# A change to a kernel

A Trainium2 kernel in Tile for eight cores. Each change is traced through the code before it is run; then its result is given, and at the end why.

## The inputs

From the reference program:

~~~python
kernel_name = 'mk_macaron_d1_jaxref_r8_251d3d'
~~~

The reference program's inputs, by name, type and shape, before any split over the cores:

~~~text
L0_attn_x: bfloat16 [4, 1024, 128]
L0_attn_w_attn: bfloat16 [384, 128]
L0_attn_b_attn: bfloat16 [384]
L0_attn_la_attn: bfloat16 [32, 128]
L0_attn_lb_attn: bfloat16 [384, 32]
L0_attn_w_proj: bfloat16 [128, 128]
L0_attn_b_proj: bfloat16 [128]
L0_attn_la_proj: bfloat16 [32, 128]
L0_attn_lb_proj: bfloat16 [128, 32]
L0_ffn_wg_red: bfloat16 [16, 128]
L0_ffn_wg: bfloat16 [8, 16]
L0_ffn_w1: bfloat16 [8, 128, 512]
L0_ffn_b1: bfloat16 [8, 512]
L0_ffn_w2: bfloat16 [8, 512, 128]
L0_ffn_b2: bfloat16 [8, 128]
~~~

## The kernel

This version passes the check below.

~~~python
import numpy as np
from concourse import mybir, bass
import concourse.replica_groups as rg
from concourse.libnrt import PhysicalAddress
BF = mybir.dt.bfloat16
F32 = mybir.dt.float32
I32 = mybir.dt.int32
AF = mybir.ActivationFunctionType
OP = mybir.AluOpType
AX = mybir.AxisListType
POOL = mybir.EngineType.Pool
PE = mybir.EngineType.PE
ACT = mybir.EngineType.Activation
NE = 8
SC = 1.0 / np.sqrt(8.0)
def input_shard_spec():
    return {"L0_attn_x": (("core_a", "core_b"), None, None)}
def _route(arm, rank):
    base = arm.logical - arm.logical % 8
    ph = rg.logical_to_physical_core_id(base + rank, arm.node_id_4)
    pa = PhysicalAddress.from_phys(ph, node_id=arm.node_id_4)
    return dict(pid=pa.pnc, routing_id=pa.rid, dma_engine_mask=rg.get_dma_mask_from_physical(int(arm) % 128, ph))
def kernel(tc, ins, outs):
    nc = tc.nc
    I = {k.replace("L0_", ""): v for k, v in ins.items()}
    with (
        tc.sbuf_pool(name="cst", bufs=1) as cst,
        tc.sbuf_pool(name="wk", bufs=2) as wk,
        tc.sbuf_pool(name="pp", bufs=10) as pp,
        tc.psum_pool(name="psS", bufs=2) as psS,
        tc.psum_pool(name="psY", bufs=2) as psY,
        tc.psum_pool(name="psM", bufs=2) as psM,
    ):
        def mf32(nm):
            return psM.tile([128, 512], F32, name=nm, tag="M")
        def mbf(nm):
            return psM.tile([128, 1024], BF, name=nm, tag="M")
        identf = cst.tile([128, 128], F32, name="identf")
        nc.gpsimd.memset(identf[:], 1.0)
        nc.gpsimd.affine_select(out=identf[:], in_=identf[:], pattern=[[1, 128]], base=0, channel_multiplier=-1, compare_op=OP.is_equal, fill=0.0)
        ident = cst.tile([128, 128], BF, name="ident")
        nc.gpsimd.tensor_copy(ident[:], identf[:])
        Tb = cst.tile([128, 128], BF, name="Tb")
        nc.gpsimd.affine_select(out=Tb[:], in_=identf[:], pattern=[[0, 128]], base=-127, channel_multiplier=1, compare_op=OP.not_equal, fill=-1.0)
        mhalf = cst.tile([128, 2], F32, name="mhalf")
        nc.vector.memset(mhalf[:], -0.5)
        zz = cst.tile([128, 512], BF, name="zz")
        nc.vector.memset(zz[:], 0.0)
        pid = nc.sync.partition_id()
        par = nc.sync.snap(pid % 2)
        xb = cst.tile([128, 4, 128], BF, name="xb")
        xv = I["attn_x"][0].rearrange("(t i two) c -> i t two c", two=2, i=128)
        w1s = cst.tile([128, NE, 512], BF, name="w1s")
        w1p = cst.tile([128, NE, 512], BF, name="w1p")
        w2s = cst.tile([128, NE, 4, 128], BF, name="w2s")
        wgr = cst.tile([16, 128], BF, name="wgr")
        wgs = cst.tile([NE, 16], BF, name="wgs")
        b2s = cst.tile([NE, 128], BF, name="b2s")
        def ldw1(eng, e):
            eng.dma_start(out=w1s[:, e:e + 2], in_=I["ffn_w1"][e:e + 2].rearrange("e c h -> c e h"))
        nc.sync.dma_start(out=xb[:, 0:2], in_=xv[:, 0:2, bass.ds(par, 1), :])
        ldw1(nc.scalar, 0)
        nc.scalar.dma_start(out=wgs[:], in_=I["ffn_wg"][:, :])
        nc.scalar.dma_start(out=wgr[:], in_=I["ffn_wg_red"][:, :])
        nc.sync.dma_start(out=xb[:, 2:4], in_=xv[:, 2:4, bass.ds(par, 1), :])
        for e in range(2, NE, 2):
            ldw1(nc.sync, e)
        for e in range(0, NE, 2):
            nc.sync.dma_start(out=w2s[:, e:e + 2], in_=I["ffn_w2"][e:e + 2].rearrange("e (p j) c -> p e (j c)", p=128).rearrange("p e (j c) -> p e j c", c=128))
        misc = np.zeros((128, 4 + 32 + 2), np.float32)
        for j in range(4):
            misc[:, j] = (np.arange(128) // 8) % 4 == j
        misc[:, 4:36] = np.tile(np.arange(8, 0, -1), 4)[None, :]
        misc[:, 36:38] = 1.0
        misc[1, 36] = 0.0
        misc_d = nc.inline_tensor(misc, "c_misc")
        misc = cst.tile([128, 36], F32, name="misc")
        wat = cst.tile([128, 3, 128], BF, name="wat")
        lbt = cst.tile([128, 3, 32], BF, name="lbt")
        la = cst.tile([32, 128], BF, name="la")
        wpt = cst.tile([128, 128], BF, name="wpt")
        lbp = cst.tile([128, 32], BF, name="lbp")
        lap = cst.tile([32, 128], BF, name="lap")
        bat = cst.tile([1, 384], BF, name="bat")
        bpr = cst.tile([1, 128], BF, name="bpr")
        v0 = cst.tile([128, 1], F32, name="v0")
        nc.gpsimd.dma_start(out=w1p[127:128], in_=I["ffn_b1"][:, :].unsqueeze(0))
        nc.gpsimd.dma_start(out=misc[:], in_=misc_d[:, 0:36])
        nc.gpsimd.dma_start(out=b2s[:], in_=I["ffn_b2"][:, :])
        nc.gpsimd.dma_start(out=la[:], in_=I["attn_la_attn"][:, :])
        nc.gpsimd.dma_start(out=bat[:], in_=I["attn_b_attn"][:].unsqueeze(0))
        nc.gpsimd.dma_start(out=lap[:], in_=I["attn_la_proj"][:, :])
        nc.gpsimd.dma_start(out=bpr[:], in_=I["attn_b_proj"][:].unsqueeze(0))
        nc.sync.dma_start(out=wat[:], in_=I["attn_w_attn"].rearrange("(a p) c -> p a c", p=128))
        nc.sync.dma_start(out=lbt[:], in_=I["attn_lb_attn"].rearrange("(a p) c -> p a c", p=128))
        nc.sync.dma_start(out=wpt[:], in_=I["attn_w_proj"][:, :])
        nc.sync.dma_start(out=lbp[:], in_=I["attn_lb_proj"][:, :])
        nc.sync.dma_start(out=v0[:], in_=misc_d[:, 36:38][:, bass.ds(par, 1)])
        onesb = cst.tile([1, 128], BF, name="onesb")
        nc.vector.memset(onesb[:], 1.0)
        xnf = []
        for a in range(4):
            t_ = cst.tile([128, 2, 128], BF, name=f"xnf{a}")
            nc.vector.memset(t_[:, :, 127:128], 1.0)
            xnf.append(t_)
        rev = misc[:, 4:36].rearrange("p (t e) -> p t e", t=4)
        vs = cst.tile([128, 8, 16, 9], BF, name="vs")
        nc.vector.memset(vs[:], 1.0)
        xpeer = cst.tile([128, 520], BF, name="xpeer")
        nc.vector.memset(xpeer[:], 0)
        gath = cst.tile([128, 4, 4, 2, 128], BF, name="gath")
        nc.vector.memset(gath[:], 0)
        nc.scalar.preload_act_table(AF.Gelu)
        pz = psM.tile([128, 512], F32, name="pz", tag="M")
        for _ in range(9):
            nc.tensor.matmul(pz[:], lhsT=zz[:, 0:128], rhs=zz[:], start=True, stop=True, skip_group_check=True)
        def warm(n):
            for _ in range(n):
                nc.tensor.matmul(pz[:], lhsT=zz[:, 0:128], rhs=zz[:], start=True, stop=True, skip_group_check=True)
        def w1prep(e):
            pu = psS.tile([128, 2, 512], F32, name="puw", tag="S")
            for k in range(2):
                nc.tensor.matmul(pu[:, k], lhsT=Tb[:], rhs=w1s[:, e + k], start=True, stop=True, skip_group_check=True)
            nc.scalar.activation(w1p[0:127, e:e + 2], pu[0:127], AF.Copy)
        wc = cst.tile([128, 8], F32, name="wc")
        def gate_w():
            wsq = cst.tile([NE, 16], F32, name="wsq")
            nc.vector.tensor_mul(wsq[:], wgs[:], wgs[:])
            wss = cst.tile([NE, 1], F32, name="wss")
            nc.vector.tensor_reduce(out=wss[:], in_=wsq[:], axis=AX.X, op=OP.add)
            nc.vector.tensor_scalar_max(wss[:], wss[:], 1e-8)
            nc.gpsimd.tensor_tensor(out=wss[:], in0=wss[:], in1=mhalf[0:NE, 0:1], op=OP.pow)
            wrs = wss[:]
            wrm = cst.tile([16, 1], F32, name="wrm")
            nc.vector.tensor_reduce(out=wrm[:], in_=wgr[:], axis=AX.X, op=OP.add)
            nc.vector.tensor_scalar_mul(wrm[:], wrm[:], 1.0 / 128)
            wgrf = cst.tile([16, 128], F32, name="wgrf")
            nc.vector.tensor_scalar(out=wgrf[:], in0=wgr[:], scalar1=wrm[:], scalar2=None, op0=OP.subtract)
            wgf = cst.tile([NE, 16], F32, name="wgf")
            nc.vector.tensor_scalar_mul(wgf[:], wgs[:], wrs)
            yield
            psw = mf32("psw")
            nc.tensor.transpose(psw[0:16, 0:8], wgf[:], identf[0:8, 0:8])
            wgT = cst.tile([16, 8], F32, name="wgT")
            nc.vector.tensor_copy(wgT[:], psw[0:16, 0:8])
            yield
            nc.tensor.matmul(psw[:, 8:16], lhsT=wgrf[:], rhs=wgT[:], start=True, stop=True)
            nc.vector.tensor_copy(wc[:], psw[:, 8:16])
        def ln(xf, h, nm, dst, ncol, res, gap=0):
            st = wk.tile([128, 2, 6], F32, name="st" + nm)
            mv = wk.tile([128, 2, 2], F32, name="mv" + nm)
            for k in range(2):
                nc.vector.bn_stats(out=st[:, k], in_=xf[:, 2 * h + k])
                nc.vector.bn_aggr(out=mv[:, k], in_=st[:, k])
            yt = wk.tile([128, 2], F32, name="rs" + nm)
            nc.gpsimd.tensor_scalar(out=yt[:], in0=mv[:, :, 1], scalar1=1e-5, scalar2=None, op0=OP.add)
            nc.gpsimd.tensor_tensor(out=yt[:], in0=yt[:], in1=mhalf[:], op=OP.pow)
            y = yt[:]
            for k in range(2):
                nc.vector.tensor_scalar(out=dst[:, k, 0:ncol], in0=xf[:, 2 * h + k, 0:ncol], scalar1=mv[:, k, 0:1], scalar2=y[:, k:k + 1], op0=OP.subtract, op1=OP.mult)
            res["rs"] = y
            for _ in range(gap):
                yield
            ptr = mbf("ptr")
            for k in range(2):
                nc.tensor.transpose(ptr[:, 128 * k:128 * k + 128], dst[:, k], ident[:])
            xnT = wk.tile([128, 256], BF, name="xnT" + nm)
            nc.vector.tensor_copy(xnT[:], ptr[:, 0:256])
            res["xnT"] = xnT
        def gating(xf, ts, nm, bf, rss, ress):
            n = len(ts)
            xTs = []
            for a in range(0, n, 2):
                pt = mbf("ptx") if bf else mf32("ptx")
                for k in range(2):
                    nc.tensor.transpose(pt[:, 128 * k:128 * k + 128], xf[:, ts[a + k]], (ident if bf else identf)[:])
                xT = wk.tile([128, 256], F32, name=f"xT{a}" + nm)
                nc.vector.tensor_copy(xT[:], pt[:, 0:256])
                xTs.append(xT)
            yield
            plg = mf32("plg")
            for a in range(n):
                nc.tensor.matmul(plg[:, 8 * a:8 * a + 8], lhsT=xTs[a // 2][:, 128 * (a % 2):128 * (a % 2) + 128], rhs=wc[:], start=True, stop=True, skip_group_check=True)
            pl = plg[:, 0:8 * n].rearrange("p (t e) -> p t e", t=n)
            bc = [128, n, NE]
            mx = wk.tile([128, n], F32, name="mx" + nm)
            nc.vector.tensor_reduce(out=mx[:], in_=pl, axis=AX.X, op=OP.max)
            d = wk.tile(bc, F32, name="d" + nm)
            nc.vector.tensor_sub(d[:], pl, mx[:].unsqueeze(2).to_broadcast(bc))
            eq = wk.tile(bc, F32, name="eq" + nm)
            nc.vector.scalar_tensor_tensor(out=eq[:], in0=d[:], scalar=0.0, in1=rev[:, 0:n], op0=OP.is_equal, op1=OP.mult)
            ds = wk.tile(bc, F32, name="ds" + nm)
            for a, rs in enumerate(r_["rs"] for r_ in rss):
                nc.vector.tensor_mul(ds[:, 2 * a:2 * a + 2], d[:, 2 * a:2 * a + 2], rs.unsqueeze(2).to_broadcast([128, 2, NE]))
            m2 = wk.tile([128, n], F32, name="m2" + nm)
            nc.vector.tensor_reduce(out=m2[:], in_=eq[:], axis=AX.X, op=OP.max)
            oh = wk.tile(bc, BF, name="oh" + nm)
            nc.vector.tensor_tensor(out=oh[:], in0=eq[:], in1=m2[:].unsqueeze(2).to_broadcast(bc), op=OP.is_equal)
            yield
            yield
            th = wk.tile(bc, F32, name="th" + nm)
            nc.scalar.activation(th[:], ds[:], AF.Tanh, scale=0.5)
            pot = mbf("pot")
            for a in range(n):
                nc.tensor.transpose(pot[0:8, 128 * a:128 * a + 128], oh[:, a], ident[:])
            ohT = wk.tile([8, 128 * n], BF, name="ohT" + nm)
            nc.vector.tensor_copy(ohT[:], pot[0:8, 0:128 * n])
            nc.vector.tensor_scalar(out=th[:], in0=th[:], scalar1=-1.0, scalar2=1.0, op0=OP.mult, op1=OP.add)
            nc.vector.reciprocal(th[:], th[:])
            sm = wk.tile([128, n], F32, name="sm" + nm)
            nc.vector.tensor_reduce(out=sm[:], in_=th[:], axis=AX.X, op=OP.add)
            nc.vector.tensor_scalar(out=sm[:], in0=sm[:], scalar1=4.0, scalar2=-16.0, op0=OP.mult, op1=OP.add)
            nc.vector.reciprocal(sm[:], sm[:])
            fac = wk.tile(bc, F32, name="fac" + nm)
            nc.vector.tensor_mul(fac[:], oh[:], sm[:].unsqueeze(2).to_broadcast(bc))
            yield
            pb = mf32("pb")
            acc = wk.tile([128, n, 128], F32, name="acc" + nm)
            for a in range(n):
                nc.tensor.matmul(pb[:, 128 * a:128 * a + 128], lhsT=ohT[:, 128 * a:128 * a + 128], rhs=b2s[:], start=True, stop=True, skip_group_check=True)
            for a in range(n):
                nc.vector.scalar_tensor_tensor(out=acc[:, a], in0=pb[:, 128 * a:128 * a + 128], scalar=sm[:, a:a + 1], in1=xf[:, ts[a]], op0=OP.mult, op1=OP.add)
            for a, res in enumerate(ress):
                res["acc"] = acc[:, 2 * a:2 * a + 2]
                res["fac"] = fac[:, 2 * a:2 * a + 2]
        def ffn_main(res, xo_of, hook):
            hhs = {}
            def up(e):
                pu = psS.tile([128, 2, 512], F32, name="pu", tag="S")
                for jj in range(4):
                    nc.tensor.matmul(pu[:, jj // 2, 256 * (jj % 2):256 * (jj % 2) + 256], lhsT=w1p[:, e].rearrange("c (p j) -> c j p", j=4)[:, jj], rhs=res["xnT"][:], start=True, stop=True, skip_group_check=True)
                hh = wk.tile([128, 4, 256], BF, name="hh", tag="hh", bufs=4)
                nc.scalar.activation(hh[:], pu[:].rearrange("p a (b c) -> p (a b) c", b=2), AF.Gelu)
                hhs[e] = hh
            up(0)
            pend = []
            for e in range(NE):
                if e + 1 < NE:
                    up(e + 1)
                hh = hhs[e]
                po = psY.tile([128, 2, 128], F32, name="po", tag="Y")
                for k in range(2):
                    for jj in range(4):
                        nc.tensor.matmul(po[:, k], lhsT=hh[:, jj, 128 * k:128 * k + 128], rhs=w2s[:, e, jj], start=(jj == 0), stop=(jj == 3), skip_group_check=True)
                    pend.append((e, k, po))
                hook(e)
                if "fac" in res:
                    for e_, k, po_ in pend:
                        fac, acc = res["fac"], res["acc"]
                        nc.vector.scalar_tensor_tensor(out=acc[:, k] if e_ < NE - 1 else xo_of(k), in0=po_[:, k], scalar=fac[:, k, e_:e_ + 1], in1=acc[:, k], op0=OP.mult, op1=OP.add)
                    pend = []
        def fold(wsrc, n, lbsrc, lasrc, dst):
            ptr = mbf("ptrw")
            for a in range(n):
                nc.tensor.transpose(ptr[0:32, 128 * a:128 * a + 128], lbsrc[:, a], ident[:])
            lbT = wk.tile([32, 384], BF, name="lbT")
            nc.scalar.activation(lbT[:, 0:128 * n], ptr[0:32, 0:128 * n], AF.Copy, scale=0.5)
            yield
            pf = mf32("pf")
            for a in range(n):
                nc.tensor.matmul(pf[:, 128 * a:128 * a + 128], lhsT=wsrc[:, a], rhs=ident[:], start=True, stop=False, skip_group_check=True)
                nc.tensor.matmul(pf[:, 128 * a:128 * a + 128], lhsT=lasrc[:], rhs=lbT[:, 128 * a:128 * a + 128], start=False, stop=True, skip_group_check=True)
            nc.scalar.activation(dst, pf[:, 0:128 * n], AF.Copy)
        AT = cst.tile([128, 384], BF, name="AT")
        PT = cst.tile([128, 128], BF, name="PT")
        bqc = cst.tile([128, 2], F32, name="bqc")
        bbc = cst.tile([128, 128], F32, name="bbc")
        def attn_prep():
            yield from fold(wat, 3, lbt, la, AT[:])
            yield
            yield from fold(wpt[:].unsqueeze(1), 1, lbp[:].unsqueeze(1), lap, PT[:])
            yield
            pbq = mf32("pbq")
            for a, s in enumerate((0, 256)):
                nc.tensor.matmul(pbq[:, a:a + 1], lhsT=bat[:, s:s + 128], rhs=onesb[:, 0:1], start=True, stop=True, skip_group_check=True)
            nc.vector.tensor_copy(bqc[:], pbq[:, 0:2])
            bvc = cst.tile([128, 1], BF, name="bvc")
            nc.vector.tensor_copy(bvc[:], bqc[:, 1:2])
            yield
            nc.tensor.matmul(pbq[0:1, 128:256], lhsT=bvc[:], rhs=PT[:], start=True, stop=True, skip_group_check=True)
            pbv = cst.tile([1, 128], BF, name="pbv")
            nc.vector.tensor_copy(pbv[:], pbq[0:1, 128:256])
            yield
            nc.tensor.matmul(pbq[:, 256:384], lhsT=onesb[:], rhs=bpr[:], start=True, stop=False, skip_group_check=True)
            nc.tensor.matmul(pbq[:, 256:384], lhsT=onesb[:], rhs=pbv[:], start=False, stop=True, skip_group_check=True)
            nc.vector.tensor_copy(bbc[:], pbq[:, 256:384])
        x1 = cst.tile([128, 4, 128], F32, name="x1")
        x1b = cst.tile([128, 4, 128], F32, name="x1b")
        x2 = cst.tile([128, 4, 128], F32, name="x2")
        xall = cst.tile([128, 8, 64, 2], BF, name="xall")
        qm = [cst.tile([128, 4, 256], BF, name=f"qm{h}") for h in range(2)]
        kT = [cst.tile([128, 4, 128], BF, name=f"kT{h}") for h in range(2)]
        def run(g):
            for _ in g:
                pass
        class Q:
            def __init__(self, *g):
                self.g = list(g)
            def step(self, n=1):
                for _ in range(n):
                    while self.g:
                        try:
                            next(self.g[0])
                            break
                        except StopIteration:
                            self.g.pop(0)
            def drain(self):
                while self.g:
                    self.step()
        def wait(n):
            for _ in range(n):
                yield
        with tc.collective(replica_groups=[list(range(8))], shared_outs=[xpeer[:], gath[:]], sems=4) as cc:
            def lnb(h, gap):
                xn = wk.tile([128, 2, 128], BF, name="xnb")
                res = {}
                yield from ln(x1, h, "b", xn, 128, res, gap)
                xnT = res["xnT"]
                for arm in tc.SwitchCoreId([POOL], n=128):
                    sh = arm.logical % 2
                    cc.remote_dma(xpeer[:, 256 * h + sh:256 * h + sh + 256], xnT[:], remote_sem=cc.sems[h], **_route(arm, (arm.logical % 8) ^ 1))
                cc.wait_inc(cc.sems[h], 16, acquire=[xpeer[:, 256 * h:256 * h + 257]])
                nc.vector.tensor_copy(xall[:, 4 * h:4 * h + 4, :, 0], xnT[:].rearrange("p (m i) -> p m i", m=4))
                yield
                pq = mf32("pq")
                nc.tensor.matmul(pq[:, 0:256], lhsT=AT[:, 0:128], rhs=xnT[:], start=True, stop=True)
                qf = wk.tile([128, 256], BF, name="qf")
                nc.vector.tensor_scalar_add(qf[:], pq[:, 0:256], bqc[:, 0:1])
                for jj in range(4):
                    nc.vector.tensor_scalar_mul(qm[h][:, jj], qf[:], misc[:, jj:jj + 1])
                nc.gpsimd.tensor_add(x1b[:, 2 * h:2 * h + 2], x1[:, 2 * h:2 * h + 2], bbc[:].unsqueeze(1).to_broadcast([128, 2, 128]))
                yield
            def kv(h):
                nc.vector.tensor_copy(xall[:, 4 * h:4 * h + 4, :, 1], xpeer[:, 256 * h:256 * h + 256].rearrange("p (m i) -> p m i", m=4))
                pk = mf32("pk")
                nc.tensor.matmul(pk[:], lhsT=AT[:, 128:256], rhs=xall[:, 4 * h:4 * h + 4].rearrange("p m i s -> p (m i s)"), start=True, stop=True)
                if h == 0:
                    nc.scalar.activation(kT[h][:].rearrange("p m i -> p (m i)"), pk[:], AF.Copy)
                else:
                    nc.vector.tensor_copy(kT[h][:].rearrange("p m i -> p (m i)"), pk[:])
                pv_ = mf32("pv")
                for k in range(4):
                    nc.tensor.matmul(pv_[:, 128 * k:128 * k + 128], lhsT=xall[:, 4 * h + k].rearrange("p i s -> p (i s)"), rhs=AT[:, 256:384], start=True, stop=True, skip_group_check=True)
                nc.vector.tensor_copy(vs[:, 4 * h:4 * h + 4, :, 0:8], pv_[:].rearrange("p (m h d) -> p m h d", m=4, h=16))
                if h == 0:
                    nc.vector.tensor_scalar_mul(vs[:, 0], vs[:, 0], v0[:])
                yield
            def attn(h, hook):
                ya = psY.tile([128, 2, 16, 9], F32, name="ya", tag="Y")
                b0 = 4 * h
                def piece(S, b, off, r, jj, m):
                    q0 = max(0, 64 * (m - b0))
                    n = 256 - q0
                    nc.tensor.matmul(S[:, b, off:off + n], lhsT=kT[m // 4][32 * r:32 * r + 32, m % 4], rhs=qm[h][32 * r:32 * r + 32, jj, q0:256], start=True, stop=True, skip_group_check=True)
                    return off + n
                def causal(ap, n):
                    nc.gpsimd.affine_select(out=ap, in_=ap, pattern=[[0, n], [2, 64]], base=1, channel_multiplier=-1, compare_op=OP.is_ge, fill=0.0)
                loc = {}
                def shared(rp):
                    S = psS.tile([128, 2, 512], F32, name="S", tag="S")
                    P = pp.tile([128, 2, 512], BF, name="Psh", tag="Psh", bufs=2)
                    for jj in range(4):
                        for b, r in enumerate(rp):
                            piece(S, b, 128 * jj, r, jj, b0 + 2)
                            loc[(r, jj, b0 + 2)] = (P, b, 128 * jj)
                    nc.scalar.activation(P[:], S[:], AF.Exp, scale=SC)
                    causal(P[:].rearrange("p b (j i) -> p (b j) i", j=4)[:, :, 0:64], 8)
                def tile_(rp, jj, ms):
                    S = psS.tile([128, 2, 512], F32, name="S", tag="S")
                    P = pp.tile([128, 2, 512], BF, name="P", tag="P")
                    offs = [0, 0]
                    for m in ms:
                        for b, r in enumerate(rp):
                            loc[(r, jj, m)] = (P, b, offs[b])
                            offs[b] = piece(S, b, offs[b], r, jj, m)
                    nc.scalar.activation(P[:], S[:], AF.Exp, scale=SC)
                    if ms[0] == b0:
                        for off in (0, 256, 448):
                            causal(P[:, :, off:off + 64], 2)
                def pvs(keys):
                    full, part = [], []
                    for r, jj, m in keys:
                        Pt, b, off = loc[(r, jj, m)]
                        hd = 4 * r + jj
                        for u in range(2):
                            q0 = 128 * u - max(0, 64 * (m - b0))
                            if q0 >= 0:
                                full.append((ya[:, u, hd], Pt[:, b, off + q0:off + q0 + 128], vs[:, m, hd]))
                            elif q0 == -64:
                                part.append((ya[64:128, u, hd], Pt[:, b, off:off + 64], vs[:, m, hd]))
                    for dst, lhsT, rhs in full + part:
                        nc.tensor.matmul(dst, lhsT=lhsT, rhs=rhs, start=False, stop=True, skip_group_check=True)
                nc.tensor.matmul(ya[:].rearrange("p u h d -> p (u h d)"), lhsT=zz[:, 0:128], rhs=zz[:, 0:288], start=True, stop=True, skip_group_check=True)
                steps = []
                for rp in ((0, 1), (2, 3)):
                    steps.append((lambda rp=rp: shared(rp), [(r, jj, b0 + 2) for jj in range(4) for r in rp]))
                    for jj in range(4):
                        for ms in ([[0, 1], [2, 3]] if h else []) + [[b0, b0 + 1, b0 + 3]]:
                            steps.append((lambda rp=rp, jj=jj, ms=ms: tile_(rp, jj, ms), [(r, jj, m) for m in ms for r in rp]))
                LAG = 2
                for n_, (f, _) in enumerate(steps):
                    f()
                    if n_ >= LAG:
                        pvs(steps[n_ - LAG][1])
                    hook(n_)
                for n_ in range(len(steps) - LAG, len(steps)):
                    pvs(steps[n_][1])
                return ya
            def proj(h, ya):
                rec = wk.tile([128, 2, 16], F32, name="rec")
                nc.vector.reciprocal(rec[:], ya[:, :, :, 8])
                yb = wk.tile([128, 2, 128], BF, name="yb")
                nc.vector.tensor_mul(yb[:].rearrange("p u (h d) -> p (u h) d", h=16), ya[:, :, :, 0:8].rearrange("p u h d -> p (u h) d"), rec[:].rearrange("p u h -> p (u h)").unsqueeze(2).to_broadcast([128, 32, 8]))
                yield
                pyt = mbf("pyt")
                for u in range(2):
                    nc.tensor.transpose(pyt[:, 128 * u:128 * u + 128], yb[:, u], ident[:])
                yT = wk.tile([128, 256], BF, name="yT")
                nc.vector.tensor_copy(yT[:], pyt[:, 0:256])
                yield
                pw = mf32("pw")
                for u in range(2):
                    nc.tensor.matmul(pw[:, 128 * u:128 * u + 128], lhsT=yT[:, 128 * u:128 * u + 128], rhs=PT[:], start=True, stop=True, skip_group_check=True)
                nc.vector.tensor_add(x2[:, 2 * h:2 * h + 2].rearrange("p t c -> p (t c)"), pw[:, 0:256], x1b[:, 2 * h:2 * h + 2].rearrange("p t c -> p (t c)"))
            def send(h):
                for arm in tc.SwitchCoreId([POOL], n=128):
                    r = arm.logical % 8
                    if r != 0:
                        for t in (2 * h, 2 * h + 1):
                            cc.remote_dma(gath[:, r // 2, t, r % 2], gath[:, 0, t, 0], remote_sem=cc.sems[2 + h], **_route(arm, 0))
                    else:
                        tot = 0
                        for k in range(1, 8):
                            s = rg.logical_to_physical_core_id(arm.logical + k, arm.node_id_4)
                            tot += 2 * bin(rg.get_dma_mask_from_physical(s, int(arm) % 128)).count("1")
                        cc.wait_inc(cc.sems[2 + h], tot, acquire=[gath[:, :, 2 * h:2 * h + 2]])
                for b in range(4):
                    o = outs[0][b].rearrange("(t i two) c -> i t (two c)", two=2, i=128)[:, 2 * h:2 * h + 2]
                    (nc.sync, nc.scalar)[b % 2].dma_start(out=o, in_=gath[:, b, 2 * h:2 * h + 2].rearrange("p t s c -> p t (s c)"))
            R = [{} for _ in range(4)]
            def gating_l(h):
                yield from gating(x2, [2 * h, 2 * h + 1], f"c{h}", False, [R[2 + h]], [R[2 + h]])
            def main():
                q = Q(lnb(1, 4), kv(1))
                ya0 = attn(0, lambda n: q.step() if n >= 1 else None)
                q.drain()
                q = Q(proj(0, ya0), ln(x2, 0, "c0", xnf[2], 127, R[2], 3), wait(1), gating_l(0))
                ya1 = attn(1, lambda n: q.step() if n >= 2 else None)
                q.drain()
                q = Q(proj(1, ya1), ln(x2, 1, "c1", xnf[3], 127, R[3], 2), gating_l(1))
                ffn_main(R[2], lambda k: gath[:, 0, k, 0], lambda e: q.step())
                q.drain()
                send(0)
                ffn_main(R[3], lambda k: gath[:, 0, 2 + k, 0], lambda e: None)
                send(1)
            with tc.manual_schedule(engines={PE, ACT}):
                lna = ln(xb, 0, "a0", xnf[0], 127, R[0], 1)
                next(lna)
                gw = gate_w()
                next(gw)
                warm(8)
                w1prep(0)
                warm(2)
                w1prep(2)
                run(lna)
            with tc.manual_schedule(engines={ACT}):
                q = Q(gw, ln(xb, 1, "a1", xnf[1], 127, R[1]), gating(xb, [0, 1, 2, 3], "a", True, [R[0], R[1]], [R[0], R[1]]), attn_prep())
                def hook_a(e):
                    q.step(2 if e == 0 else 1)
                    if e in (0, 1):
                        w1prep(4 + 2 * e)
                ffn_main(R[0], lambda k: x1[:, k], hook_a)
                q.drain()
                q = Q(lnb(0, 1), wait(2), kv(0))
                ffn_main(R[1], lambda k: x1[:, 2 + k], lambda e: q.step(1) if e > 1 else None)
                q.drain()
                main()
~~~

## The check

Each version is built for the chip and then run in the instruction-level simulator with its race detector on. The run must end, and the outputs must be finite and agree with the reference within bounds. A version can fail by a data race, a semaphore race, a deadlock, NaN or inf, wrong values, a read of memory that it has not written, or a refusal by the build. The simulator fills memory that was never written with NaN and refuses most reads of bytes that still belong to an earlier tile. Tile gives a tile its slot at its first write; tiles of one tag take their slots in the order in which the code first writes them, while other ready work may be reordered; a deadlock over slots is found when the kernel is built.

## Change 1, to the kernel above

~~~diff
--- before.py
+++ after.py
@@ -1,3 +1,4 @@
+from contextlib import nullcontext
 import numpy as np
 from concourse import mybir, bass
 import concourse.replica_groups as rg
@@ -35,46 +36,19 @@
             return psM.tile([128, 512], F32, name=nm, tag="M")
         def mbf(nm):
             return psM.tile([128, 1024], BF, name=nm, tag="M")
+        MAN = {PE, ACT, POOL, mybir.EngineType.DVE, mybir.EngineType.SP}
         identf = cst.tile([128, 128], F32, name="identf")
-        nc.gpsimd.memset(identf[:], 1.0)
-        nc.gpsimd.affine_select(out=identf[:], in_=identf[:], pattern=[[1, 128]], base=0, channel_multiplier=-1, compare_op=OP.is_equal, fill=0.0)
         ident = cst.tile([128, 128], BF, name="ident")
-        nc.gpsimd.tensor_copy(ident[:], identf[:])
         Tb = cst.tile([128, 128], BF, name="Tb")
-        nc.gpsimd.affine_select(out=Tb[:], in_=identf[:], pattern=[[0, 128]], base=-127, channel_multiplier=1, compare_op=OP.not_equal, fill=-1.0)
         mhalf = cst.tile([128, 2], F32, name="mhalf")
-        nc.vector.memset(mhalf[:], -0.5)
         zz = cst.tile([128, 512], BF, name="zz")
-        nc.vector.memset(zz[:], 0.0)
-        pid = nc.sync.partition_id()
-        par = nc.sync.snap(pid % 2)
         xb = cst.tile([128, 4, 128], BF, name="xb")
-        xv = I["attn_x"][0].rearrange("(t i two) c -> i t two c", two=2, i=128)
         w1s = cst.tile([128, NE, 512], BF, name="w1s")
         w1p = cst.tile([128, NE, 512], BF, name="w1p")
         w2s = cst.tile([128, NE, 4, 128], BF, name="w2s")
         wgr = cst.tile([16, 128], BF, name="wgr")
         wgs = cst.tile([NE, 16], BF, name="wgs")
         b2s = cst.tile([NE, 128], BF, name="b2s")
-        def ldw1(eng, e):
-            eng.dma_start(out=w1s[:, e:e + 2], in_=I["ffn_w1"][e:e + 2].rearrange("e c h -> c e h"))
-        nc.sync.dma_start(out=xb[:, 0:2], in_=xv[:, 0:2, bass.ds(par, 1), :])
-        ldw1(nc.scalar, 0)
-        nc.scalar.dma_start(out=wgs[:], in_=I["ffn_wg"][:, :])
-        nc.scalar.dma_start(out=wgr[:], in_=I["ffn_wg_red"][:, :])
-        nc.sync.dma_start(out=xb[:, 2:4], in_=xv[:, 2:4, bass.ds(par, 1), :])
-        for e in range(2, NE, 2):
-            ldw1(nc.sync, e)
-        for e in range(0, NE, 2):
-            nc.sync.dma_start(out=w2s[:, e:e + 2], in_=I["ffn_w2"][e:e + 2].rearrange("e (p j) c -> p e (j c)", p=128).rearrange("p e (j c) -> p e j c", c=128))
-        misc = np.zeros((128, 4 + 32 + 2), np.float32)
-        for j in range(4):
-            misc[:, j] = (np.arange(128) // 8) % 4 == j
-        misc[:, 4:36] = np.tile(np.arange(8, 0, -1), 4)[None, :]
-        misc[:, 36:38] = 1.0
-        misc[1, 36] = 0.0
-        misc_d = nc.inline_tensor(misc, "c_misc")
-        misc = cst.tile([128, 36], F32, name="misc")
         wat = cst.tile([128, 3, 128], BF, name="wat")
         lbt = cst.tile([128, 3, 32], BF, name="lbt")
         la = cst.tile([32, 128], BF, name="la")
@@ -84,39 +58,59 @@
         bat = cst.tile([1, 384], BF, name="bat")
         bpr = cst.tile([1, 128], BF, name="bpr")
         v0 = cst.tile([128, 1], F32, name="v0")
-        nc.gpsimd.dma_start(out=w1p[127:128], in_=I["ffn_b1"][:, :].unsqueeze(0))
-        nc.gpsimd.dma_start(out=misc[:], in_=misc_d[:, 0:36])
-        nc.gpsimd.dma_start(out=b2s[:], in_=I["ffn_b2"][:, :])
-        nc.gpsimd.dma_start(out=la[:], in_=I["attn_la_attn"][:, :])
-        nc.gpsimd.dma_start(out=bat[:], in_=I["attn_b_attn"][:].unsqueeze(0))
-        nc.gpsimd.dma_start(out=lap[:], in_=I["attn_la_proj"][:, :])
-        nc.gpsimd.dma_start(out=bpr[:], in_=I["attn_b_proj"][:].unsqueeze(0))
-        nc.sync.dma_start(out=wat[:], in_=I["attn_w_attn"].rearrange("(a p) c -> p a c", p=128))
-        nc.sync.dma_start(out=lbt[:], in_=I["attn_lb_attn"].rearrange("(a p) c -> p a c", p=128))
-        nc.sync.dma_start(out=wpt[:], in_=I["attn_w_proj"][:, :])
-        nc.sync.dma_start(out=lbp[:], in_=I["attn_lb_proj"][:, :])
-        nc.sync.dma_start(out=v0[:], in_=misc_d[:, 36:38][:, bass.ds(par, 1)])
         onesb = cst.tile([1, 128], BF, name="onesb")
-        nc.vector.memset(onesb[:], 1.0)
-        xnf = []
-        for a in range(4):
-            t_ = cst.tile([128, 2, 128], BF, name=f"xnf{a}")
-            nc.vector.memset(t_[:, :, 127:128], 1.0)
-            xnf.append(t_)
+        vs = cst.tile([128, 8, 16, 9], BF, name="vs")
+        xpeer = cst.tile([128, 520], BF, name="xpeer")
+        gath = cst.tile([128, 4, 4, 2, 128], BF, name="gath")
+        xnf = [cst.tile([128, 2, 128], BF, name=f"xnf{a}") for a in range(4)]
+        misc = np.zeros((128, 4 + 32 + 2), np.float32)
+        for j in range(4):
+            misc[:, j] = (np.arange(128) // 8) % 4 == j
+        misc[:, 4:36] = np.tile(np.arange(8, 0, -1), 4)[None, :]
+        misc[:, 36:38] = 1.0
+        misc[1, 36] = 0.0
+        misc_d = nc.inline_tensor(misc, "c_misc")
+        misc = cst.tile([128, 36], F32, name="misc")
         rev = misc[:, 4:36].rearrange("p (t e) -> p t e", t=4)
-        vs = cst.tile([128, 8, 16, 9], BF, name="vs")
-        nc.vector.memset(vs[:], 1.0)
-        xpeer = cst.tile([128, 520], BF, name="xpeer")
-        nc.vector.memset(xpeer[:], 0)
-        gath = cst.tile([128, 4, 4, 2, 128], BF, name="gath")
-        nc.vector.memset(gath[:], 0)
-        nc.scalar.preload_act_table(AF.Gelu)
         pz = psM.tile([128, 512], F32, name="pz", tag="M")
-        for _ in range(9):
-            nc.tensor.matmul(pz[:], lhsT=zz[:, 0:128], rhs=zz[:], start=True, stop=True, skip_group_check=True)
         def warm(n):
             for _ in range(n):
                 nc.tensor.matmul(pz[:], lhsT=zz[:, 0:128], rhs=zz[:], start=True, stop=True, skip_group_check=True)
+        def ldw1(eng, e):
+            eng.dma_start(out=w1s[:, e:e + 2], in_=I["ffn_w1"][e:e + 2].rearrange("e c h -> c e h"))
+        nc.vector.memset(zz[:], 0.0)
+        nc.vector.memset(xpeer[:], 0)
+        nc.vector.memset(gath[:], 0)
+        def setup():
+            pid = nc.sync.partition_id()
+            par = nc.sync.snap(pid % 2)
+            xv = I["attn_x"][0].rearrange("(t i two) c -> i t two c", two=2, i=128)
+            nc.sync.dma_start(out=xb[:, 0:2], in_=xv[:, 0:2, bass.ds(par, 1), :])
+            ldw1(nc.scalar, 0)
+            nc.scalar.dma_start(out=wgs[:], in_=I["ffn_wg"][:, :])
+            nc.scalar.dma_start(out=wgr[:], in_=I["ffn_wg_red"][:, :])
+            nc.scalar.dma_start(out=misc[:], in_=misc_d[:, 0:36])
+            nc.sync.dma_start(out=xb[:, 2:4], in_=xv[:, 2:4, bass.ds(par, 1), :])
+            for e in range(2, NE, 2):
+                ldw1(nc.sync, e)
+            for e in range(0, NE, 2):
+                nc.sync.dma_start(out=w2s[:, e:e + 2], in_=I["ffn_w2"][e:e + 2].rearrange("e (p j) c -> p e (j c)", p=128).rearrange("p e (j c) -> p e j c", c=128))
+            nc.sync.dma_start(out=wat[:], in_=I["attn_w_attn"].rearrange("(a p) c -> p a c", p=128))
+            nc.sync.dma_start(out=lbt[:], in_=I["attn_lb_attn"].rearrange("(a p) c -> p a c", p=128))
+            nc.sync.dma_start(out=wpt[:], in_=I["attn_w_proj"][:, :])
+            nc.sync.dma_start(out=lbp[:], in_=I["attn_lb_proj"][:, :])
+            nc.sync.dma_start(out=v0[:], in_=misc_d[:, 36:38][:, bass.ds(par, 1)])
+            nc.gpsimd.memset(identf[:], 1.0)
+            nc.gpsimd.affine_select(out=identf[:], in_=identf[:], pattern=[[1, 128]], base=0, channel_multiplier=-1, compare_op=OP.is_equal, fill=0.0)
+            nc.gpsimd.affine_select(out=Tb[:], in_=identf[:], pattern=[[0, 128]], base=-127, channel_multiplier=1, compare_op=OP.not_equal, fill=-1.0)
+            nc.gpsimd.tensor_copy(ident[:], identf[:])
+            nc.gpsimd.dma_start(out=w1p[127:128], in_=I["ffn_b1"][:, :].unsqueeze(0))
+            nc.gpsimd.dma_start(out=b2s[:], in_=I["ffn_b2"][:, :])
+            nc.vector.memset(mhalf[:], -0.5)
+            nc.vector.memset(onesb[:], 1.0)
+            for a in range(4):
+                nc.vector.memset(xnf[a][:, :, 127:128], 1.0)
+            nc.scalar.preload_act_table(AF.Gelu)
         def w1prep(e):
             pu = psS.tile([128, 2, 512], F32, name="puw", tag="S")
             for k in range(2):
@@ -294,13 +288,15 @@
             for _ in g:
                 pass
         class Q:
-            def __init__(self, *g):
+            def __init__(self, *g, urgent=True):
                 self.g = list(g)
+                self.u = urgent
             def step(self, n=1):
                 for _ in range(n):
                     while self.g:
                         try:
-                            next(self.g[0])
+                            with tc.high_priority() if self.u else nullcontext():
+                                next(self.g[0])
                             break
                         except StopIteration:
                             self.g.pop(0)
@@ -453,18 +449,26 @@
                 send(0)
                 ffn_main(R[3], lambda k: gath[:, 0, 2 + k, 0], lambda e: None)
                 send(1)
-            with tc.manual_schedule(engines={PE, ACT}):
+            with tc.manual_schedule(engines=MAN):
+                setup()
                 lna = ln(xb, 0, "a0", xnf[0], 127, R[0], 1)
                 next(lna)
                 gw = gate_w()
                 next(gw)
-                warm(8)
+                lnb1 = ln(xb, 1, "a1", xnf[1], 127, R[1], 1)
+                warm(9)
                 w1prep(0)
-                warm(2)
+                warm(3)
                 w1prep(2)
                 run(lna)
+                next(lnb1)
+                nc.vector.memset(vs[:], 1.0)
+                nc.gpsimd.dma_start(out=la[:], in_=I["attn_la_attn"][:, :])
+                nc.gpsimd.dma_start(out=bat[:], in_=I["attn_b_attn"][:].unsqueeze(0))
+                nc.gpsimd.dma_start(out=lap[:], in_=I["attn_la_proj"][:, :])
+                nc.gpsimd.dma_start(out=bpr[:], in_=I["attn_b_proj"][:].unsqueeze(0))
             with tc.manual_schedule(engines={ACT}):
-                q = Q(gw, ln(xb, 1, "a1", xnf[1], 127, R[1]), gating(xb, [0, 1, 2, 3], "a", True, [R[0], R[1]], [R[0], R[1]]), attn_prep())
+                q = Q(gw, lnb1, gating(xb, [0, 1, 2, 3], "a", True, [R[0], R[1]], [R[0], R[1]]), attn_prep())
                 def hook_a(e):
                     q.step(2 if e == 0 else 1)
                     if e in (0, 1):
~~~

### Trace

1. The hunks in order.
 - The import of `nullcontext`.
 - The set `MAN`: PE, ACT, POOL, DVE, SP. The constants' writes, the loads and the register reads leave the top of the kernel; the `cst.tile` calls stay, with equal shapes.
 - The DMA block goes; `vs`, `xpeer`, `gath`, `xnf` and `misc` are declared together. `zz`, `xpeer` and `gath` are still memset there. A function `setup()` holds most of the rest; `misc` loads on the ACT queue. The nine top-level matmuls on `pz` (tag M) go.
 - `Q.step` wraps `next` in `tc.high_priority()`.
 - The first manual block covers all five engines, calls `setup()`, starts `lnb1` with gap 1, changes `warm` to 9 and 3, writes `vs`, and issues four POOL loads (`la`, `bat`, `lap`, `bpr`).
 - The second block's queue takes `lnb1` in place of a fresh `ln`.

2. Is every removed write still made before its first read? Old writes against new places:
 - `identf`, `Tb`, `ident`, `mhalf`, `onesb`, `xnf` column 127: `setup()`.
 - `xb`, `w1s`, `w2s`, `wgs`, `wgr`, `wat`, `lbt`, `wpt`, `lbp`, `v0`, `b2s`, `w1p[127:128]`, `misc`: `setup()`.
 - `vs`, `la`, `bat`, `lap`, `bpr`: the end of the first block.
 `setup()` is the first call in the block, so `next(lna)` (reads `xb`, `mhalf`), `gate_w` (reads `wgs`, `wgr`) and `w1prep(0)` (reads `Tb`, `w1s`) come later in code. `la` is first read in `fold`, inside `attn_prep`, in the second block; `vs` in `kv(0)`, later still. The list has no gap.

3. Does `misc` inside `setup()` mean the numpy array or the tile? The name is rebound to `cst.tile([128, 36], ...)` before `setup()` runs, and a closure reads the name when called, so `misc[:]` is the tile of 36 columns, and `misc_d[:, 0:36]` has the same shape. `rev` is a view cut before the write; a slot comes with the first write, and `rev` is read only in `gating`. Consistent.

4. The shared tiles: could a peer's remote write reach `xpeer` before the local memset? `nc.vector.memset(xpeer[:], 0)` and the one for `gath` stand before `with tc.collective(...)`, as before; they did not move into `setup()`, which runs inside. Their order against the collective's entry is therefore what it was.

5. Can the five-engine fixed order deadlock? Engine by engine:
 - POOL: memset, two `affine_select`, copy, two loads, the pow pair of `lna`, the pow of `gate_w`, the pair of `lnb1`, four loads.
 - DVE: memsets of `mhalf`, `onesb`, four of `xnf`, then `bn_stats`/`bn_aggr` of `lna`, its `tensor_scalar` pair, `gate_w`, the `xnT` copy, `lnb1`, `vs`.
 The POOL pow of `lna` waits for DVE statistics and `mhalf`, both earlier in code; DVE's `tensor_scalar` waits for that pow, also earlier. Every wait goes backward in one code order, so no cycle forms. ACT: four DMA issues, the table preload, then the Copies of `w1prep`, which wait for PE matmuls, which wait for `Tb` and `w1s`. Closed too.

6. Slots of tag M (two): `pz` is now first written by `warm(9)`, the first M write. `run(lna)` takes the second slot for `ptr`. The last use of `pz` is `warm(3)`, before `run(lna)`. The next tile is `psw` in the second block and can take `pz`'s slot after those twelve matmuls. Tag S: the two `puw` tiles, each freed by its Copy. No tile is held across its successor.

7. Generator counts. At e=0, `q.step(2)`: the first step resumes `gw` to its second yield. The second step finishes `gw`, pops it, resumes `lnb1` past its single gap yield (already used by `next(lnb1)`), finishes and pops it, then runs `gating` to its first yield. Formerly the gap-0 `ln` ran whole in that same step, so `gating` begins at the same hook. `R[1]["xnT"]` exists long before `ffn_main(R[1])`, and `R[1]["rs"]` before `gating` reads `rss` after its first yield. The middle hooks, e=1 to 6, and the last, e=7, followed by `q.drain()`, advance as before.

8. A `StopIteration` now leaves through a `with`. If `high_priority` is a generator-based context manager, Python's contextlib returns the original `StopIteration` rather than a `RuntimeError`, so `except StopIteration` still pops. Whether the priority is restored then is not printed; either way it influences order, not dependencies.

9. Does raised priority break slots? Take the earliest unscheduled instruction in code order: its predecessors are done, and tiles of a tag are first written in code order, so no later tile can have taken its slot. `po` tiles held in `pend` until `fac` exists use at most what code order needs: e=0 to 3 is the stretch to check. `gating` yields once at e=0, twice by e=1 and e=2, and hooks are at unchanged places, so the demand on the two Y slots is unchanged.

10. Do hoisted PE operations corrupt an open PSUM group? The Trainium skill's PSUM page says a `first_mm` clears bits over the whole bank in the quadrants written. Queue-step tiles (`pf`, `pbq`, `pq`) have their own M banks; `po` and `pu` lie in Y and S banks. In `pf`, the second `start=True` for a=1 could only hurt if it passed a=0's `start=False`; all these carry one raised level and go to one tensor's bank, for which Tile keeps PE queue order. Priority across tiles does not enter that bank.

11. Could a hoisted `wait_inc` in `lnb` block POOL for ever? The sequence is remote DMA to rank^1, then `cc.wait_inc(cc.sems[h], 16, acquire=...)`. In code order the send stays ahead of the wait. All cores run one schedule: everything before the first wait can finish on both partners, including the send that supplies 16. h=1 uses `sems[1]`, so its increments cannot satisfy h=0's wait. `send` is outside `Q` and unchanged.

12. Legality: POOL operands are SBUF; ACT issuing the `misc` load is a plain HWDGE copy, fp32 to fp32. The SBUF tiles have equal shapes.

13. Forecast: no fault was found. The riskiest new element is the raised priority on the remote send and wait in `lnb`, closed by their code order and separate semaphores per h. The version is expected to pass, with residual risk in the five-engine manual block.

Verdict before the run: it passes the check (chance of passing: 77 in 100).

### Result

The version passed the check.

## Why change 1 passed

A near version failed with a data race:

~~~text
concourse.bass_interp.WorkerRaceCondition: Worker process crashed during simulation: 2 (exit code 1), 3 (exit code 1), 5 (exit code 1), 8 (exit code 1)
Worker 2 raised bass_rust.RaceCondition: Multi-core race on xpeer_135: prior op issued by core 1, current op issued by core 0 (detected on core 1)
WRITE(xpeer_135) without proper synchronization with prior op WRITE(xpeer_135) which is core 1 DVE instruction #8, but this WRITE is only synchronized with core 1 DVE instructions through #0.
Prior Instruction I-196 : DVE Memset wait:S[DMAHOSTGEN0_88]>=16 out=[dt.uint32@xpeer_135_set:[[260, 128], [1, 260]]] mode=Const constant=0  layer=timed_kernel
[cut]
~~~

From that version to this one:

~~~diff
--- before.py
+++ after.py
@@ -79,4 +79,7 @@
         def ldw1(eng, e):
             eng.dma_start(out=w1s[:, e:e + 2], in_=I["ffn_w1"][e:e + 2].rearrange("e c h -> c e h"))
+        nc.vector.memset(zz[:], 0.0)
+        nc.vector.memset(xpeer[:], 0)
+        nc.vector.memset(gath[:], 0)
         def setup():
             pid = nc.sync.partition_id()
@@ -104,11 +107,8 @@
             nc.gpsimd.dma_start(out=w1p[127:128], in_=I["ffn_b1"][:, :].unsqueeze(0))
             nc.gpsimd.dma_start(out=b2s[:], in_=I["ffn_b2"][:, :])
-            nc.vector.memset(zz[:], 0.0)
             nc.vector.memset(mhalf[:], -0.5)
             nc.vector.memset(onesb[:], 1.0)
             for a in range(4):
                 nc.vector.memset(xnf[a][:, :, 127:128], 1.0)
-            nc.vector.memset(xpeer[:], 0)
-            nc.vector.memset(gath[:], 0)
             nc.scalar.preload_act_table(AF.Gelu)
         def w1prep(e):
~~~

The place most likely to break is the moved initialisation, because `setup()` runs inside `with tc.collective(...)`. Two of the old top-level writes fill buffers that peers write: `xpeer` and `gath`. This version keeps `nc.vector.memset(xpeer[:], 0)` and `nc.vector.memset(gath[:], 0)` before that `with`.

In the near version both memsets stood in `setup()`. Its message reports a memset of `xpeer` on core 1, "DVE instruction #8", against a write issued by core 0 that is "only synchronized with core 1 DVE instructions through #0". Core 0's partner is rank 1, so the second write is the `cc.remote_dma(xpeer[...])` in `lnb`, the only line by which one core writes another core's `xpeer`. Core 1's own engine order cannot hold back core 0. A late memset would erase the received columns.

The rule comes from the message and the two placements: an initialising local write to bytes that peers write must be one that the peers' sends are ordered after. The placement before the collective gives that here; the lines that make this ordering are not printed. The `gath` memset moved in the same way; the printed part of the message names only `xpeer`.

The other writes moved into `setup()` fill only local tiles, which Tile's own dependencies order.

On a chip. No chip run of this version is shown, and a pass in the simulator leaves that open.

The trace in hindsight. The forecast was right, and step 4 decided it, though it leaned on "as before" without saying what the placement orders. False steps:

Step 9: "twice by e=1 and e=2" should be two yields by e=1 and three by e=2. "e=0 to 3" should be e=0 to 4, since `fac` is stored in hook 4. Five `po` tiles then meet two Y slots, and the third waits on reads written later in the code, so the step's argument from the earliest unscheduled instruction does not hold for it. PE, outside manual order in that block, can run the gating work meanwhile.

Step 11: "the send stays ahead of the wait" treats `wait_inc` as executing. It only declares a count and holds no engine; `kv`'s read of `xpeer` waits. Step 13 repeats this.

Step 8 is not false: it rests, as it says, on unprinted `high_priority`, and the pass settles that the build accepts it.

To carry over. When initialisation moves into a collective's scope, separate the buffers that peers write from the local ones, and check that each clear of a shared buffer stays where the peers' sends are ordered after it.
